# A change to a kernel

A Trainium2 kernel in raw Bass. Each change is traced through the code before it is run; then its result is given, and at the end why.

## The inputs

From the reference program:

~~~python
kernel_name = 'mk_sandwich_d1_jaxref_r4_c7c149'
~~~

The reference program's inputs, by name, type and shape:

~~~text
L0_attn_x: float32 [2, 4096, 256]
L0_attn_rms_w: float32 [256]
L0_attn_W_in: float32 [256, 1024]
L0_attn_conv_w: float32 [512, 1, 4]
L0_attn_conv_b: float32 [512]
L0_attn_W_x: float32 [512, 544]
L0_attn_W_dt: float32 [512, 512]
L0_attn_A_log: float32 [512, 16]
L0_attn_W_out: float32 [512, 256]
L0_ffn_router_w1: float32 [256, 128]
L0_ffn_router_w2: float32 [128, 16]
L0_ffn_w1: float32 [16, 256, 512]
L0_ffn_w2: float32 [16, 256, 512]
L0_ffn_w3: float32 [16, 512, 256]
~~~

## The kernel

This version passes the check below. Parts that the changes do not touch are left out, as marked.

~~~python
from contextlib import ExitStack
import concourse.bass as bass
from concourse import mybir
ALU = mybir.AluOpType
ACT = mybir.ActivationFunctionType
AX = mybir.AxisListType
F32 = mybir.dt.float32
U32 = mybir.dt.uint32
P = 128
T = 512
SUB = T // P
DM = 256
DI = 512
NS = 16
TAPS = 4
KC = DM // P
DC = DI // P
UNITS = 64
# ... lines 19 to 29 left out
EXPERT = 2 * KC * DFF + FC * DM
RING, ROOM = 11, 8
# ... lines 32 to 35 left out
REP_DMAS = 16 * 16
BC_DMAS = 4 * 16
PREP = dict(
# ... lines 39 to 49 stand in the diff
    act_lg=89, store_lg=90)
HEAD_AT = 30
EARLY = (2, 3, 4, 5, 10, 11, 12, 16, 27, 28, 29, 30, 31, 32, 33, 44, 45, 46, 47, 48, 49, 50, 51, 52)
# ... lines 53 to 56 left out
GATED_AT = 9
VECTOR_QUADS = (0, 2, 4, 6, 8, 10, 12, 13, 14, 15)
# ... lines 59 to 67 stand in the diff
    return sum(q < quad for q in quads)
def decay_bank(t):
# ... lines 70 to 78 left out
def expert_views(flat):
    one = KC * DFF
    return (flat[:, 0:one].rearrange("p (k f) -> p k f", k=KC), flat[:, one:2 * one].rearrange("p (k f) -> p k f", k=KC),
            flat[:, 2 * one:].rearrange("p (k f) -> p k f", k=FC))
def atleast(eng, sem, value):
    if isinstance(value, int) and value <= 0:
        return
    eng.wait_ge(sem, value)
def sandwich(nc, x, rms_w, W_in, conv_w, conv_b, W_x, W_dt, A_log, W_out, r_w1, r_w2, w1, w2, w3, out):
    B, S, _ = x.shape
# ... lines 89 to 99 left out
    with ExitStack() as whole:
# ... lines 101 to 104 left out
        ident = sb("ident", [P, P])
        mhalf = sb("mhalf", [P, 2 * SUB])
        sel = Selection()
        sel.segment = late_s // SEGS
        sel.width = width
        sel.room = sb("room", [P, ROOM * EXPERT])
        sel.xt = sb("xt", [P, SUB * DM])
        sel.lg = sel.xt[:, 0:sel.segment]
        sel.xnt = sb("xnt", [P, KC * T])
        sel.cand = sel.xnt[0:R, 0:width]
        sel.best = sb("best", [P, CAP])
        sel.place = sb("place", [P, CAP], U32)
        sel.placef = sb("placef", [P, CAP])
        sel.token = sb("token", [P, CAP], U32)
        sel.mass = sb("mass", [P, 1])
        sel.negm = sb("negm", [P, 1])
        sel.seg0 = sb("seg0", [P, 1])
        sel.second = sb("second", [P, 1])
        sel.first_row = sb("first_row", [P, 1])
        sel.ramp = sb("ramp", [R, R])
        sel.row_base = sb("row_base", [R, 1])
        sel.of_batch = sb("of_batch", [R, B])
        sel.pick = sb("pick", [R, E])
        sel.masses = sb("masses", [R, SEGS + 1])
        sel.d_wt = [sem(f"expert_loaded_{r}") for r in range(RING)]
        sel.d_cand, sel.d_mass, sel.d_last, sel.d_tab = (sem("candidates_loaded"), sem("masses_loaded"), sem("last_logits_loaded"),
                                                         sem("table_stored"))
        scan_layers(nc, sem, TILES, S, ident, mhalf, sel, xf, outf, rms_w, W_in, conv_w, conv_b, W_x, W_dt, A_log, W_out,
                    r_w1, r_w2, w1, w2, w3, hid_dram, acc_dram, lg_dram, bc_dram, tab_dram)
        experts(nc, sem, B, S, ident, mhalf, sel, outf, w1, w2, w3, hid_dram, acc_dram, tab_dram)
def scan_layers(nc, sem, TILES, S, ident, mhalf, sel, xf, outf, rms_w, W_in, conv_w, conv_b, W_x, W_dt, A_log, W_out,
                r_w1, r_w2, w1, w2, w3, hid_dram, acc_dram, lg_dram, bc_dram, tab_dram):
    with ExitStack() as ctx:
# ... lines 138 to 141 left out
        pa = ps("pa", [P, 3, T])
        pb = ps("pb", [P, 2, T])
        py = ps("py", [P, T])
        pp = ps("pp", [P, T])
        po = ps("po", [P, T])
        w_in = sb("w_in", [P, KC, 2 * DI])
        w_conv = sb("w_conv", [P, DC, TAPS, P])
        cw = sb("cw", [P, DC, TAPS])
        w_dtx = sb("w_dtx", [P, DC, DI])
# ... lines 151 to 162 left out
        xnt = sel.xnt[:].rearrange("p (k t) -> p k t", k=KC)
# ... lines 164 to 175 left out
        xs = sb("xs", [P, DC, T])
        gate = sb("gate", [P, 2, DC, T])
        bc = sb("bc", [4 * NS, T])
        du = sb("du", [P, DC, 2, T])
        rep = sel.room[:, 16 * T:32 * T].rearrange("p (c j k t) -> p c j k t", c=2, j=4, k=2)
# ... lines 181 to 196 left out
        logs = late[:].rearrange("p (c t) -> p c t", c=DC)
        wxs, wxt, wdt = h[:, 0], h[:, 1], h[:, 2]
        d_wx, d_win, d_conv, d_wdt, d_alog, d_wout, d_zero = (
# ... lines 200 to 204 left out
        s_arow, s_wxt, s_wxc, s_wp, s_wpc = (sem("a_spread"), sem("w_x_transposed"), sem("w_x_copied"),
# ... lines 206 to 212 left out
        s_pp, s_free = sem("prep_bank_full"), sem("prep_bank_free")
        s_xs, s_sg = sem("xs_ready"), sem("gate_ready")
        s_res, s_rese = sem("residual_product"), sem("residual_copied")
        d_bcs, d_crep, d_brep, s_brep = (sem("bc_stored"), sem("c_loaded"), sem("b_loaded"),
                                         [sem(f"b_spread_{n}") for n in range(len(SPREADS))])
        s_abs, s_sp, s_o1, s_ln, s_s, s_o2 = (sem("softplus_abs"), sem("softplus_exp"), sem("softplus_head"),
                                              sem("softplus_ln"), sem("softplus_sum"), sem("softplus_rest"))
        s_dt, s_u = sem("dt_ready"), sem("u_ready")
        d_rep = [sem(f"rep_loaded_{c}") for c in range(DC)]
        d_xo, s_wo, s_z, s_dp, s_pw2, s_nm2 = (sem("xo_loaded"), sem("out_product"), sem("z_ready"), sem("post_step"),
                                               sem("post_rstd"), sem("post_mean_scaled"))
        s_z2, s_x1, d_x1, s_hid, d_hid = (sem("z_normalised"), sem("x1_ready"), sem("x1_stored"), sem("hid_ready"),
                                          sem("hid_stored"))
        s_ht, s_hte, s_rh, s_raw, s_rs, s_w2, s_lg, d_lg = (
# ... lines 227 to 234 left out
        table = tab_dram.rearrange("(r c) o -> r (c o)", c=sel.width)
        def rows(i, par):
            if isinstance(i, int):
                return par * S + (i // 2) * T
            return (i - par) * (T // 2) + par * S
        def all_steps(eng, run):
            run(0, 0, False, False, True, True, True)
            run(1, 1, False, True, True, True, True)
            with eng.Fori(0, (TILES - 4) // 2) as k:
                run(2 * k + 2, 0, True, True, True, True, True)
# ... lines 245 to 249 left out
        with nc.Block() as block:
            @block.sync
            def _(sp):
                def settled(*values):
                    for value in values:
                        if not isinstance(value, int):
                            sp.compute_val(value)
                def load_x(i, par):
                    atleast(sp, s_pp, NU * (i - 1) + KC)
                    sp.dma_start(xt[:], xf[bass.ds(rows(i, par), T), :].rearrange("(s p) d -> p s d", p=P)).then_inc(d_x, 16)
                def load_xo(i, par):
                    atleast(sp, s_x1, i)
                    if isinstance(i, int) and i == 0:
# ... lines 263 to 285 stand in the diff
                                               NP * tile + made_by(POOL_QUADS, quad))
                            settled(ready, used, even, odd)
                            sp.wait_ge(s_dt, ready)
                            sp.wait_ge(s_u, ready)
# ... lines 290 to 296 stand in the diff
                    if t == POST["store_x1"]:
                        if not isinstance(j, int):
# ... lines 299 to 302 left out
                    if t == POST["store_hid"]:
                        if not isinstance(j, int):
                            sp.compute_val(rows(j, par) * (2 * DM) * 4)
                        sp.wait_ge(s_hid, j + 1)
                        sp.dma_start(hid_dram[bass.ds(rows(j, par), T), 0:DM].rearrange("(s p) d -> p s d", p=P), hid).then_inc(d_hid, 16)
                    if t == POST["store_lg"]:
                        col = (j // 2) * T if isinstance(j, int) else (j - par) * (T // 2)
# ... lines 310 to 315 left out
                        sp.dma_start(lg_dram[par * E:(par + 1) * E, bass.ds(col, T)], ht[0:E, 1, :]).then_inc(d_lg, 16)
                def step(i, par, has_late, has_prev, has_cur, has_next, has_second):
                    for t in range(UNITS):
# ... lines 319 to 332 left out
                        if has_cur and not has_next and t == EARLY_LOAD:
                            sp.wait_ge(d_lg, 16 * (TILES - 2))
                            sp.wait_ge(s_pp, NU * (TILES - 1) + KC)
# ... lines 336 to 357 left out
                sp.dma_start(w_in[:], W_in.rearrange("(c p) j -> p c j", p=P)).then_inc(d_win, 16)
                sp.dma_start(cb[:], conv_b.rearrange("(c p) -> p c", p=P), allow_slow_non_contiguous=True).then_inc(d_conv, 16)
                sp.dma_start(wxs, W_x[:, 0:DI].rearrange("(c p) j -> p c j", p=P)).then_inc(d_wx, 16)
                sp.dma_start(wdt, W_dt.rearrange("(c p) j -> p c j", p=P)).then_inc(d_wdt, 16)
                sp.dma_start(w_bc[:], W_x[:, DI:DI + 2 * NS].rearrange("(c p) j -> p c j", p=P)).then_inc(d_wdt, 16)
                sp.dma_start(a_nat[:], A_log.rearrange("(c p) n -> p c n", p=P)).then_inc(d_alog, 16)
                load_x(1, 1)
                sp.dma_start(w_out[:], W_out.rearrange("(c p) j -> p c j", p=P)).then_inc(d_wout, 16)
                sp.dma_start(rw1[:], r_w1.rearrange("(c p) j -> p c j", p=P)).then_inc(d_wout, 16)
# ... lines 367 to 373 stand in the diff
                for r in range(0, acc_dram.shape[0], T):
                    sp.dma_start(acc_dram[r:r + T, :].rearrange("(s p) d -> p s d", p=P),
# ... lines 376 to 378 left out
                sp.wait_ge(d_hid, 16 * TILES)
                sp.wait_ge(d_zero, 16 * (acc_dram.shape[0] // T))
            @block.tensor
            def _(pe):
                def sum_states(quad, i):
# ... lines 384 to 387 left out
                    for j in range(4):
                        mm = pe.matmul(py[32 * j:32 * j + 32, :], blk[:], h[:, quad % 4, j, :],
# ... lines 390 to 412 stand in the diff
                                for tap in (2 * n, 2 * n + 1):
                                    mm = pe.matmul(pp[:], w_conv[:, m, tap, :], xsp[:, m % 2, tap:tap + T],
# ... lines 415 to 431 stand in the diff
                                bank_free("bc")
                            for k in (2 * n, 2 * n + 1):
                                mm = pe.matmul(pp[32 * par:32 * par + 32, :], w_bc[:, k, :], xs[:, k, :], start=(k == 0),
                                               stop=(k == DC - 1), tile_position=(0, 32 * par))
# ... lines 436 to 442 stand in the diff
                                for k in (2 * n, 2 * n + 1):
                                    mm = pe.matmul(pp[:], w_dtx[:, k, c * P:(c + 1) * P], xs[:, k, :],
                                                   start=(k == 0), stop=(k == DC - 1))
# ... lines 446 to 452 stand in the diff
                            pe.matmul(pb[:, bank, :], sel_b[b:b + 32, g, :], bc[b:b + 32, :], start=True, stop=True,
                                      tile_position=(b, 0)).then_inc(s_brep[n], 1)
                def post(t, j, par, second):
                    for step in range(8):
                        if t == POST["pe_out"][step]:
# ... lines 458 to 463 left out
                            for n in range(2 * (step % 4), 2 * (step % 4) + 2):
                                s, k = 2 * half + n // DC, n % DC
                                mm = pe.matmul(po[:, (s % 2) * DM:(s % 2 + 1) * DM], gate[:, par, k, s * P:(s + 1) * P],
                                               w_out[:, k, :], start=(k == 0), stop=(k == DC - 1))
                            if step % 4 == 3:
                                mm.then_inc(s_wo, 1)
                    for k, at in enumerate(POST["pe_ht"]):
                        if t == at:
                            pe.wait_ge(s_hid, j + 1)
                            if k == 0:
                                pe.wait_ge(s_z, 2 * j + 2)
                                atleast(pe, s_lg, j)
                                if second:
                                    pe.wait_ge(s_dt, DC * (j + 3))
                            else:
                                pe.wait_ge(s_hte, 2 * j + 1)
                            for s in range(SUB):
                                mm = pe.transpose(po[:, s * P:(s + 1) * P], hid[:, s, k * P:(k + 1) * P], ident[:])
                            mm.then_inc(s_ht, 1)
                    for k in range(KC):
                        if t == POST["pe_w1"][k]:
                            if k == 0:
                                pe.wait_ge(s_hte, 2 * j + 2)
                            mm = pe.matmul(po[:], rw1[:, k, :], ht[:, k, :], start=(k == 0), stop=(k == KC - 1))
                            if k == KC - 1:
                                mm.then_inc(s_rh, 1)
                def logits(j, last):
# ... lines 491 to 495 left out
                    pe.matmul(po[0:E, :], rw2[:], ht[:, 0, :], start=True, stop=True).then_inc(s_w2, 1)
                def step(i, par, has_late, has_prev, has_cur, has_next, has_second):
                    for t in range(UNITS):
# ... lines 499 to 508 left out
                        if has_cur:
                            prep(UNITS + t, i, par)
                        if has_next:
                            prep(t, i + 1, 1 - par)
                        if has_second:
                            prep(t - UNITS, i + 2, par)
                        if has_prev:
# ... lines 516 to 545 stand in the diff
                            for r in range(4):
                                mm = pe.matmul(py[32 * r:32 * r + 32, 16 * j:16 * j + 16], ident[:, 32 * j:32 * j + 32],
# ... lines 548 to 559 stand in the diff
            def _(act):
                def head(t, i):
                    if t == 2:
# ... lines 563 to 565 left out
                        act.activation(var[:, 0:SUB], mv[:, :, 1], ACT.Identity, bias=eps[:, 0:1])
                        act.activation(var[:, SUB:], mv[:, :, 1], ACT.Identity, scale=1.0 + EPS, bias=eps[:, 1:2]).then_inc(s_st, 1)
                    if t == 11:
                        act.wait_ge(s_nm, i + 1)
                        for s in range(SUB):
                            ins = act.activation(xt[:, s, :], xt[:, s, :], ACT.Identity, scale=rs[:, SUB + s:SUB + s + 1],
# ... lines 572 to 634 stand in the diff
                            atleast(act, s_dt, DC * i + c)
                            act.activation(po[:], du[:, c, 1, :], ACT.Identity, bias=1.0).then_inc(s_s, 1)
                def post(t, j, par, second):
                    for n in range(2):
                        if t == POST["stats"][n] + 2:
# ... lines 640 to 642 left out
                            act.activation(var2[:], mv2[:, :, 1], ACT.Identity, bias=eps[:, 0:1]).then_inc(s_dp, 1)
                    if t == POST["z2"]:
                        act.wait_ge(s_nm2, 2 * j + 1)
                        for s in range(SUB):
                            ins = act.activation(z[:, s, :], z[:, s, :], ACT.Identity, scale=rs2[:, s:s + 1],
                                                 bias=nm2[:, s:s + 1])
                        ins.then_inc(s_z2, 1)
                    if t == POST["hid"]:
# ... lines 651 to 653 left out
                        if second:
                            act.wait_ge(s_o2, DC * (j + 3))
                        for s in range(SUB):
                            ins = act.activation(hid[:, s, :], z[:, s, :], ACT.Identity, scale=rs2[:, s:s + 1],
                                                 bias=nm2[:, s:s + 1])
                        ins.then_inc(s_hid, 1)
                    for k, at in enumerate(POST["act_ht"]):
                        if t == at:
                            act.wait_ge(s_ht, 2 * j + k + 1)
# ... lines 663 to 668 left out
                            act.copy(ht[:, k, :], po[:]).then_inc(s_hte, 1)
                    if t == POST["raw"]:
                        act.wait_ge(s_rh, j + 1)
                        act.copy(ht[:, 0, :], po[:]).then_inc(s_raw, 1)
# ... lines 673 to 675 left out
                    if t == POST["act_lg"]:
                        act.wait_ge(s_w2, j + 1)
                        act.copy(ht[0:E, 1, :], po[0:E, :]).then_inc(s_lg, 1)
                def save(quad, i, par):
                    act.wait_ge(s_scan, UNITS * i + 4 * quad + 4)
                    act.copy(carry[:, par, 4 * quad:4 * quad + 4], h[:, quad % 4, :, T - 1]).then_inc(s_carry, 1)
                def decays(t, i):
                    c = t // 16
                    if t % 16 == 0:
                        act.wait_ge(d_rep[c], REP_DMAS * (i + 1))
# ... lines 686 to 688 left out
                def step(i, par, has_late, has_prev, has_cur, has_next, has_second):
                    for t in range(UNITS):
# ... lines 691 to 710 left out
                        if has_prev and not has_cur and t == EARLY_EXP:
                            act.wait_ge(s_negm, 1)
                            act.activation(xs[:].rearrange("p c t -> p (c t)")[:, 0:sel.segment], sel.lg, ACT.Exp, bias=sel.negm[:],
                                           accum_out=sel.mass[:]).then_inc(s_mass, 1)
                act.wait_ge(s_const, 2)
                for t in range(UNITS - HEAD_AT):
# ... lines 717 to 738 stand in the diff
                    decays(t, 0)
                all_steps(act, step)
            @block.vector
            def _(v):
                def head(t, i):
# ... lines 744 to 748 left out
                    if t == 1:
                        v.wait_ge(s_st, 3 * i + 1)
                        v.memset(pad[:], 0)
                        for s in range(SUB):
# ... lines 753 to 770 stand in the diff
                    if at == 0:
                        for s in range(SUB):
                            ins = v.bn_stats(st2[:, s, :], src[:, s, :])
                        ins.then_inc(s_dp, 1)
                    if at == 1:
# ... lines 776 to 780 left out
                def post(t, j, par):
                    for half, at in enumerate(POST["dve_z"]):
# ... lines 783 to 803 left out
                def inputs(quad, i):
                    c, g = quad // 4, quad % 4
                    if g == 0:
                        v.wait_ge(d_rep[c], REP_DMAS * (i + 1))
# ... lines 808 to 813 left out
                    v.tensor_tensor(bq[:, quad % 2], rep[:, c % 2, :, 1, :],
                                    pb[:, pb_bank, :].unsqueeze(1).broadcast_to((P, 4, T)), ALU.mult).then_inc(s_bd, 1)
# ... lines 816 to 828 left out
                def gated(c, i, par):
                    v.wait_ge(s_sum, QUADS * i + 4 * c + 4)
                    v.wait_ge(s_sg, i + 1)
                    v.tensor_tensor(gate[:, par, c, :], py[:], gate[:, par, c, :], ALU.mult).then_inc(s_gate, 1)
# ... lines 833 to 858 left out
                def constants():
# ... lines 860 to 883 left out
                    v.tensor_tensor(sel.ramp[:], sel.ramp[:], ident[0:R, 0:R], ALU.mult).then_inc(s_pre, 1)
# ... lines 885 to 925 left out
                for c in range(DC):
                    for tap in range(TAPS):
                        ins = v.tensor_scalar(w_conv[:, c, tap, :], ident[:], cw[:, c, tap:tap + 1], None, ALU.mult)
                ins.then_inc(s_win, 1)
                v.wait_ge(s_id, 3)
                v.tensor_reduce(blk[:], ident[:].rearrange("p (k r) -> p r k", r=32), AX.X, ALU.add).then_inc(s_sel, 1)
                for g in range(4):
                    for b in range(2):
                        ins = v.tensor_copy(sel_b[32 * b:32 * b + 32, g, :].rearrange("p (r d) -> p r d", r=4),
                                            ident[32 * b:32 * b + 32, 32 * b + 4 * g:32 * b + 4 * g + 4].unsqueeze(2)
                                            .broadcast_to((2 * NS, 4, 32)))
                ins.then_inc(s_sel, 1)
# ... lines 938 to 944 stand in the diff
                all_steps(v, step)
            @block.gpsimd
            def _(pool):
                def head(t, i):
                    if t == 3:
                        pool.wait_ge(s_st, 3 * i + 3)
                        atleast(pool, s_xn, i)
                        atleast(pool, s_r1, i)
                        pool.tensor_tensor(rs[:], var[:], mhalf[:], ALU.pow).then_inc(s_pw, 1)
# ... lines 954 to 961 stand in the diff
                def post(t, j, par):
                    for n, at in enumerate(POST["pow"]):
                        if t == at:
# ... lines 965 to 975 left out
                def inputs(quad, i):
                    c, g = quad // 4, quad % 4
                    if g == 1:
                        pool.wait_ge(d_rep[c], REP_DMAS * (i + 1))
# ... lines 980 to 990 left out
                def step(i, par, has_late, has_prev, has_cur, has_next, has_second):
                    for t in range(UNITS):
# ... lines 993 to 1002 left out
                        if has_next:
                            prep(t, i + 1, 1 - par)
                        if has_second:
                            prep(t - UNITS, i + 2, par)
# ... lines 1007 to 1009 left out
                pool.memset(ident[:], 1.0).then_inc(s_id, 1)
                pool.wait_ge(s_id, 1)
                pool.affine_select(out=ident[:], in_=ident[:], compare_op=ALU.is_equal, fill=0.0, base=0,
                                   pattern=[[-1, P]], channel_multiplier=1).then_inc(s_id, 2)
                pool.wait_ge(s_const, 2)
                for t in range(UNITS - HEAD_AT):
# ... lines 1016 to 1022 stand in the diff
    GROUPS = ((0, 5), (5, 10), (10, 13), (13, 16))
    HALF = 10
# ... lines 1025 to 1027 left out
    with ExitStack() as ctx:
# ... lines 1029 to 1072 left out
        def weights(e):
            at = e % RING
            flat = sel.room[:, at * EXPERT:(at + 1) * EXPERT] if at < ROOM else more[:, at - ROOM, :]
            return expert_views(flat)
        with nc.Block() as block:
# ... lines 1078 to 1085 left out
            def _(v):
# ... lines 1087 to 1135 left out
                def statistics(g):
                    first, stop = GROUPS[g]
                    if g == 0:
                        v.tensor_copy(rowf[:], rowid[:]).then_inc(s_lose, 1)
                    v.wait_ge(d_cb[g], 16 * (stop - first))
# ... lines 1141 to 1143 left out
                    v.tensor_tensor(loser[:, first:stop], comb[:, first:stop, DM], above[:, first:stop], ALU.is_ge).then_inc(s_lose, 1)
# ... lines 1145 to 1149 left out
                    v.tensor_scalar(fvar[:, first:stop], fmv[:, first:stop, 1], EPS, None, ALU.add).then_inc(s_fv, 1)
                    v.wait_ge(s_lose, g + 2)
                    v.scalar_tensor_tensor(out=dest[:, first:stop], in0=loser[:, first:stop], scalar=float(2 * B * S),
                                           in1=rowf[:, first:stop], op0=ALU.mult, op1=ALU.add).then_inc(s_dest, 1)
                def mean(g):
                    first, stop = GROUPS[g]
                    v.wait_ge(s_fp, g + 1)
                    v.scalar_tensor_tensor(out=fnm[:, first:stop], in0=fmv[:, first:stop, 0], scalar=-1.0,
                                           in1=frs[:, first:stop], op0=ALU.mult, op1=ALU.mult).then_inc(s_fn, 1)
# ... lines 1159 to 1180 left out
            def _(act):
# ... lines 1182 to 1184 left out
                act.activation(tops[:], tops[:], ACT.Exp, bias=small[:, 0:1]).then_inc(s_kx, 1)
# ... lines 1186 to 1197 left out
                def normalised(g):
                    act.wait_ge(s_fn, g + 1)
                    for e in range(*GROUPS[g]):
                        act.activation(comb[:, e, 0:DM], comb[:, e, 0:DM], ACT.Identity, scale=frs[:, e:e + 1],
                                       bias=fnm[:, e:e + 1]).then_inc(s_fa, 1)
# ... lines 1203 to 1216 left out
            def _(pe):
# ... lines 1218 to 1220 left out
                def transposed(e):
# ... lines 1222 to 1224 left out
                    for k in range(KC):
                        mm = pe.transpose(pt[:, k * P:(k + 1) * P], taken[:, e, k * P:(k + 1) * P], ident[:])
# ... lines 1227 to 1332 left out
~~~

## The check

Each version is built for the chip and then run in the instruction-level simulator with its race detector on. The run must end, and the outputs must be finite and agree with the reference within bounds. A version can fail by a data race, a semaphore race, a deadlock, NaN or inf, wrong values, a read of memory that it has not written, or a refusal by the build. The simulator fills memory that was never written with NaN and refuses most reads of bytes that still belong to an earlier tile.

## Change 1, to the kernel above

~~~diff
--- before.py
+++ after.py
@@ -39,11 +39,27 @@
     pe_turn=(-16, -14), act_turn=(-15, -13),
     pe_in=(-13, -7, -1, 5), act_in=(-11, -5, 1, 7), pe_conv=((-10, -9), (-4, -3), (2, 3), (8, 9)),
     keep_in=(-9, -3, 3, 9), act_xs=(-7, -1, 5, 11), silu_x=13,
-    pe_bc=(14, 15), act_bc=17, store_bc=18, load_c=19, load_b=60, sel=(58, 55, 111, 115),
-    pe_dt=((18, 19), (24, 25), (31, 32), (37, 38)), abs=(21, 28, 34, 40), exp=(22, 29, 35, 41), o1=(23, 30, 36, 42),
+    pe_bc=(18, 19), act_bc=21, store_bc=22, load_c=23, load_b=60, sel=(58, 55, 111, 115),
+    pe_dt=((14, 15), (23, 24), (30, 31), (37, 38)), abs=(16, 26, 33, 40), exp=(17, 27, 34, 41), o1=(18, 28, 35, 42),
     pe_res=(27, 30, 33, 36), act_res=(29, 32, 35, 38), silu_g=84, keep_r=24,
-    ln=44, s=(46, 49, 52, 55), o2=(47, 50, 53, 56), o3=(48, 51, 54, 57), u=(49, 52, 55, 58), rep=(52, 63, 79, 95))
-FIRST_SLOT = PREP["pe_turn"][0]
+    ln=((44, 0, DC),), s=(46, 49, 52, 55), o2=(47, 50, 53, 56), o3=(48, 51, 54, 57), u=(49, 52, 55, 58), rep=(52, 63, 79, 95))
+FIRST = dict(
+    pe_turn=(-16, -14), act_turn=(-15, -13),
+    pe_in=(-13, -7, -1, 5), act_in=(-11, -5, 1, 7), pe_conv=((-10, -9), (-4, -3), (2, 3), (8, 9)),
+    keep_in=(-9, -3, 3, 9), act_xs=(-7, -1, 5, 11), silu_x=13,
+    pe_dt=((15, 16), (23, 24), (30, 31), (37, 38)), abs=(17, 25, 32, 39), exp=(18, 26, 33, 40), o1=(18, 27, 34, 41),
+    pe_bc=(19, 20), act_bc=21, store_bc=25, load_c=26, load_b=27, sel=(28, 29, 111, 115),
+    ln=((19, 0, 1), (27, 1, 2), (77, 2, DC)), s=(20, 28, 79, 82), o2=(21, 29, 80, 83), o3=(22, 30, 81, 84),
+    u=(23, 31, 82, 85), rep=(24, 40, 84, 95), pe_res=(66, 68, 70, 72), act_res=(67, 69, 71, 73), silu_g=84, keep_r=30)
+SECOND = dict(
+    pe_turn=(0, 2), act_turn=(1, 3),
+    pe_in=(4, 9, 14, 19), act_in=(6, 11, 16, 21), pe_conv=((7, 8), (12, 13), (17, 18), (22, 23)),
+    keep_in=(8, 13, 18, 23), act_xs=(9, 14, 19, 24), silu_x=28,
+    pe_dt=((29, 30), (35, 36), (39, 40), (42, 43)), abs=(31, 38, 41, 45), exp=(32, 39, 42, 45), o1=(33, 40, 43, 46),
+    pe_bc=(33, 34), act_bc=35, store_bc=36, load_c=37, load_b=60, sel=(58, 55, 111, 115),
+    ln=((36, 0, 1), (48, 1, DC)), s=(38, 50, 53, 56), o2=(39, 51, 54, 57), o3=(40, 52, 55, 58),
+    u=(41, 53, 56, 59), rep=(52, 63, 79, 95), pe_res=(22, 24, 26, 30), act_res=(23, 25, 27, 31), silu_g=84, keep_r=24)
+FIRST_SLOT = FIRST["pe_turn"][0]
 POST = dict(
     load=-13, pe_out=(10, 11, 12, 13, 16, 17, 19, 20), dve_z=(15, 22), stats=(24, 42), pow=(27, 45), z2=30, x1=32,
     store_x1=35, hid=57, store_hid=59, pe_ht=(60, 63), act_ht=(62, 65), pe_w1=(66, 67), raw=70, silu=84, pe_w2=87,
@@ -59,9 +75,17 @@
 POOL_QUADS = (1, 3, 5, 7, 9, 11)
 NV, NP = len(VECTOR_QUADS), len(POOL_QUADS)
 SPREADS = ((0, 0, 0, 15), (2, 1, 2, 14), (1, 0, 13, 12), (3, 0, 15, 13))
-USES = ([("turn", k) for k in range(KC)] + [(name, m) for m in range(DC) for name in ("in", "xs")] + [("bc", 0)]
-        + [("dt", c) for c in range(DC)])
+USES = ([("turn", k) for k in range(KC)] + [(name, m) for m in range(DC) for name in ("in", "xs")]
+        + [("dt", 0), ("bc", 0)] + [("dt", c) for c in range(1, DC)])
 NU = len(USES)
+def slots(i):
+    if isinstance(i, int) and i < 2:
+        return (FIRST, SECOND)[i]
+    return PREP
+def logarithms(i, c):
+    if isinstance(i, int) and i < 2:
+        return ((1, 2, 3, 3), (4, 5, 5, 5))[i][c]
+    return i + 4
 def use(name, k=0):
     return USES.index((name, k))
 def made_by(quads, quad):
@@ -263,23 +287,24 @@
                         sp.wait_ge(sel.d_tab, 16)
                     sp.dma_start(xo[:], xf[bass.ds(rows(i, par), T), :].rearrange("(s p) d -> p s d", p=P)).then_inc(d_xo, 16)
                 def prep(t, i, par):
-                    if t == PREP["store_bc"]:
+                    at_slots = slots(i)
+                    if t == at_slots["store_bc"]:
                         sp.wait_ge(s_free, NU * i + use("bc") + 1)
                         sp.dma_start(bc_dram[par].rearrange("w g r t -> (w g r) t"), bc[32 * par:32 * par + 32, :]).then_inc(d_bcs, 16)
-                    if t == PREP["load_c"]:
+                    if t == at_slots["load_c"]:
                         settled(16 * (i + 1), QUADS * (i - 1))
                         sp.wait_ge(d_bcs, 16 * (i + 1))
                         atleast(sp, s_hc, QUADS * (i - 1))
                         for r in range(4):
                             sp.dma_start(c_rep[32 * r:32 * r + 32, par],
                                          bc_dram[par, 1, :, r, :].unsqueeze(0).broadcast_to((32, 4, T))).then_inc(d_crep, 16)
-                    if t == PREP["load_b"]:
+                    if t == at_slots["load_b"]:
                         atleast(sp, s_bp, NP * i)
                         for r in range(4):
                             sp.dma_start(b_rep[32 * r:32 * r + 32],
                                          bc_dram[par, 0, 1::2, r, :].unsqueeze(0).broadcast_to((32, 2, T))).then_inc(d_brep, 16)
                     for c in range(DC):
-                        if t == PREP["rep"][c]:
+                        if t == at_slots["rep"][c]:
                             ready = DC * i + c + 1
                             tile, quad = (i - 1, 4 * (c + 2) + 4) if c < 2 else (i, 4 * (c - 2) + 4)
                             used, even, odd = (UNITS * tile + 4 * quad, NV * tile + made_by(VECTOR_QUADS, quad),
@@ -290,7 +315,7 @@
                             atleast(sp, s_exp, used)
                             atleast(sp, s_bd, even)
                             atleast(sp, s_bp, odd)
-                            for r in range(4):
+                            for r in range(2 if isinstance(i, int) and i == 0 and c == 0 else 4):
                                 for j in range(4):
                                     sp.dma_start(rep[32 * r:32 * r + 32, c % 2, j], du[32 * j:32 * j + 32, c]).then_inc(d_rep[c], 16)
                 def post(t, j, par):
@@ -367,7 +392,6 @@
                 sp.dma_start(rw2[:], r_w2).then_inc(d_wout, 16)
                 for t in range(FIRST_SLOT, UNITS):
                     prep(t, 0, 0)
-                    prep(t - UNITS, 1, 1)
                 sp.wait_ge(s_late, 1)
                 sp.dma_start(table[:, SEGS * CAP:], late_u).then_inc(sel.d_tab, 16)
                 sp.wait_ge(s_zero, 1)
@@ -390,23 +414,24 @@
                                        start=(g == 0), stop=(g == 3), tile_position=(0, 32 * j))
                     mm.then_inc(s_sum, 1)
                 def prep(t, i, par):
+                    at_slots = slots(i)
                     def bank_free(name, k=0):
                         atleast(pe, s_free, NU * i + use(name, k))
                     for k in range(KC):
-                        if t == PREP["pe_turn"][k]:
+                        if t == at_slots["pe_turn"][k]:
                             pe.wait_ge(s_xn, i + 1)
                             bank_free("turn", k)
                             for s in range(SUB):
                                 mm = pe.transpose(pp[:, s * P:(s + 1) * P], xt[:, s, k * P:(k + 1) * P], ident[:])
                             mm.then_inc(s_pp, 1)
                     for m in range(DC):
-                        if t == PREP["pe_in"][m]:
+                        if t == at_slots["pe_in"][m]:
                             bank_free("in", m)
                             for k in range(KC):
                                 mm = pe.matmul(pp[:], w_in[:, k, m * P:(m + 1) * P], xnt[:, k, :],
                                                start=(k == 0), stop=(k == KC - 1))
                             mm.then_inc(s_pp, 1)
-                        for n, at in enumerate(PREP["pe_conv"][m]):
+                        for n, at in enumerate(at_slots["pe_conv"][m]):
                             if t == at:
                                 if n == 0:
                                     bank_free("xs", m)
@@ -415,17 +440,19 @@
                                                    start=(tap == 0), stop=(tap == TAPS - 1))
                                 if n == 1:
                                     mm.then_inc(s_pp, 1)
-                        if t == PREP["pe_res"][m]:
+                        if t == at_slots["pe_res"][m]:
                             if m == 0:
                                 atleast(pe, s_z, 2 * (i - 1))
                                 atleast(pe, s_lg, i - 2)
+                                if isinstance(i, int) and i < 2:
+                                    pe.wait_ge(s_dt, (2, DC)[i])
                             else:
                                 pe.wait_ge(s_rese, DC * i + m)
                             for k in range(KC):
                                 mm = pe.matmul(po[:], w_in[:, k, DI + m * P:DI + (m + 1) * P], xnt[:, k, :],
                                                start=(k == 0), stop=(k == KC - 1))
                             mm.then_inc(s_res, 1)
-                    for n, at in enumerate(PREP["pe_bc"]):
+                    for n, at in enumerate(at_slots["pe_bc"]):
                         if t == at:
                             if n == 0:
                                 pe.wait_ge(s_xs, i + 1)
@@ -436,7 +463,7 @@
                             if n == 1:
                                 mm.then_inc(s_pp, 1)
                     for c in range(DC):
-                        for n, at in enumerate(PREP["pe_dt"][c]):
+                        for n, at in enumerate(at_slots["pe_dt"][c]):
                             if t == at:
                                 if n == 0:
                                     bank_free("dt", c)
@@ -446,7 +473,7 @@
                                 if n == 1:
                                     mm.then_inc(s_pp, 1)
                     for n, (g, bank, quad, before) in enumerate(SPREADS):
-                        if t == PREP["sel"][n]:
+                        if t == at_slots["sel"][n]:
                             pe.wait_ge(s_free, NU * i + use("bc") + 1)
                             atleast(pe, s_bd, NV * (i - 1 if before > quad else i) + made_by(VECTOR_QUADS, before + 1))
                             b = 32 * par
@@ -516,30 +543,32 @@
                             post(t, i - 1, 1 - par, has_next)
                 pe.wait_ge(s_id, 3)
                 for t in range(FIRST_SLOT, UNITS):
-                    if t == PREP["pe_in"][0]:
+                    if t == FIRST["pe_in"][0]:
                         pe.wait_ge(s_win, 1)
-                    if t == PREP["pe_conv"][0][0]:
+                    if t == FIRST["pe_conv"][0][0]:
                         pe.wait_ge(s_win, 2)
-                        pe.wait_ge(d_wx, 16)
-                    for j in range(DC):
-                        if t == PREP["pe_conv"][j // 2][1] + 1:
-                            if j >= 2:
-                                pe.wait_ge(s_wxc, j - 1)
-                            for k in range(DC):
-                                mm = pe.transpose(pa[:, j % 2, k * P:(k + 1) * P], wxs[:, k, j * P:(j + 1) * P], ident[:])
-                            mm.then_inc(s_wxt, 1)
-                    for k in range(DC):
-                        if t == PREP["pe_conv"][2 + k // 2][1] + 1:
-                            if k == 0:
+                    for n in range(2 * DC):
+                        if t == FIRST["pe_in"][n // 2] + (1, 5)[n % 2]:
+                            if n == 0:
+                                pe.wait_ge(d_wx, 16)
+                            if n == DC:
                                 pe.wait_ge(d_wdt, 32)
                                 pe.wait_ge(s_wxc, DC)
-                            if k >= 2:
-                                pe.wait_ge(s_wpc, k - 1)
-                            for j in range(DC):
-                                mm = pe.matmul(pb[:, k % 2, :], wxt[:, j, k * P:(k + 1) * P], wdt[:, j, :],
-                                               start=(j == 0), stop=(j == DC - 1))
-                            mm.then_inc(s_wp, 1)
-                    if t == PREP["pe_bc"][0]:
+                            if n < DC:
+                                if n >= 2:
+                                    pe.wait_ge(s_wxc, n - 1)
+                                for k in range(DC):
+                                    mm = pe.transpose(pa[:, n % 2, k * P:(k + 1) * P], wxs[:, k, n * P:(n + 1) * P], ident[:])
+                                mm.then_inc(s_wxt, 1)
+                            else:
+                                k = n - DC
+                                if k >= 2:
+                                    pe.wait_ge(s_wpc, k - 1)
+                                for j in range(DC):
+                                    mm = pe.matmul(pb[:, k % 2, :], wxt[:, j, k * P:(k + 1) * P], wdt[:, j, :],
+                                                   start=(j == 0), stop=(j == DC - 1))
+                                mm.then_inc(s_wp, 1)
+                    if t == FIRST["pe_bc"][0]:
                         pe.wait_ge(s_nega, 1)
                         pe.wait_ge(s_sel, 1)
                         for j in range(4):
@@ -548,12 +577,11 @@
                                                a_nat[:].rearrange("p c (g r) -> p r c g", r=4)[:, r],
                                                start=True, stop=True, tile_position=(0, 32 * r))
                         mm.then_inc(s_arow, 1)
-                    if t == PREP["pe_dt"][0][0]:
+                    if t == FIRST["pe_dt"][0][0]:
                         pe.wait_ge(s_wpc, DC)
-                    if t == PREP["sel"][1]:
+                    if t == FIRST["sel"][0]:
                         pe.wait_ge(s_sel, 2)
                     prep(t, 0, 0)
-                    prep(t - UNITS, 1, 1)
                 pe.wait_ge(d_wout, 48)
                 all_steps(pe, step)
             @block.scalar
@@ -572,63 +600,73 @@
                                                  bias=nm[:, s:s + 1])
                         ins.then_inc(s_xn, 1)
                 def prep(t, i, par):
+                    at_slots = slots(i)
                     def filled(name, k=0):
                         act.wait_ge(s_pp, NU * i + use(name, k) + 1)
                         return pp[:]
                     for k in range(KC):
-                        if t == PREP["act_turn"][k]:
+                        if t == at_slots["act_turn"][k]:
                             full = filled("turn", k)
                             act.copy(xnt[:, k, :], full).then_inc(s_free, 1)
                     for m in range(DC):
-                        if t == PREP["act_in"][m]:
+                        if t == at_slots["act_in"][m]:
                             full = filled("in", m)
                             if m == 0:
                                 atleast(act, s_halo, DC * (i - 1))
                             act.copy(xsp[:, m % 2, 0:HALO], halo[:, par, m])
                             act.copy(xsp[:, m % 2, HALO:], full).then_inc(s_free, 1)
-                        if t == PREP["keep_in"][m]:
+                        if t == at_slots["keep_in"][m]:
                             act.wait_ge(s_free, NU * i + use("in", m) + 1)
                             act.copy(halo[:, par, m], xsp[:, m % 2, T:]).then_inc(s_halo, 1)
-                        if t == PREP["act_xs"][m]:
+                        if t == at_slots["act_xs"][m]:
                             full = filled("xs", m)
                             atleast(act, s_u, DC * (i - 1) + m + 1)
                             act.activation(xs[:, m, :], full, ACT.Identity, bias=cb[:, m:m + 1]).then_inc(s_free, 1)
-                        if t == PREP["act_res"][m]:
+                        if t == at_slots["act_res"][m]:
                             act.wait_ge(s_res, DC * i + m + 1)
                             if m == 0:
                                 atleast(act, s_wo, 2 * (i - 1))
                             act.copy(gate[:, par, m, :], po[:]).then_inc(s_rese, 1)
-                    if t == PREP["silu_x"]:
+                    if t == at_slots["silu_x"]:
                         act.wait_ge(s_free, NU * i + use("xs", DC - 1) + 1)
                         act.activation(xs[:], xs[:], ACT.Silu).then_inc(s_xs, 1)
-                    if t == PREP["silu_g"]:
+                    if t == at_slots["silu_g"]:
                         act.wait_ge(s_rese, DC * i + DC)
                         act.activation(gate[:, par], gate[:, par], ACT.Silu).then_inc(s_sg, 1)
-                    if t == PREP["act_bc"]:
+                    if t == at_slots["act_bc"]:
                         act.wait_ge(s_pp, NU * i + use("bc") + 1)
                         atleast(act, d_bcs, 16 * i)
                         for n in range(len(SPREADS)):
                             atleast(act, s_brep[n], i - 1)
                         act.copy(bc[32 * par:32 * par + 32, :], pp[32 * par:32 * par + 32, :]).then_inc(s_free, 1)
-                    if t == PREP["keep_r"]:
+                    if t == at_slots["keep_r"]:
                         atleast(act, s_z, 2 * (i - 1))
                         act.copy(r1[:, par, :], rs[:, 0:SUB]).then_inc(s_r1, 1)
                     for c in range(DC):
-                        if t == PREP["abs"][c]:
+                        if t == at_slots["abs"][c]:
                             full = filled("dt", c)
                             atleast(act, d_rep[c], REP_DMAS * i)
                             act.activation(du[:, c, 1, :], full, ACT.Abs).then_inc(s_abs, 1)
-                        if t == PREP["exp"][c]:
+                        if t == at_slots["exp"][c]:
                             act.wait_ge(s_abs, DC * i + c + 1)
                             act.activation(du[:, c, 1, :], du[:, c, 1, :], ACT.Exp, scale=-1.0).then_inc(s_sp, 1)
-                    if t == PREP["ln"]:
-                        act.wait_ge(s_sp, DC * i + DC)
-                        atleast(act, d_hid, 16 * (i - 2))
-                        atleast(act, s_ht, 2 * (i - 2))
-                        atleast(act, d_lg, 16 * (i - 2))
-                        act.activation(logs, du[:, :, 1, :], ACT.Ln, bias=1.0).then_inc(s_ln, 1)
+                    if isinstance(i, int) and i == 0 and t == at_slots["rep"][0]:
+                        act.wait_ge(s_dt, 1)
+                        act.wait_ge(s_u, 1)
+                        for r in (2, 3):
+                            for j in range(4):
+                                act.dma_start(rep[32 * r:32 * r + 32, 0, j], du[32 * j:32 * j + 32, 0]).then_inc(d_rep[0], 16)
+                    for at, first, stop in at_slots["ln"]:
+                        if t == at:
+                            act.wait_ge(s_sp, DC * i + stop)
+                            if isinstance(i, int) and i == 1:
+                                act.wait_ge(s_o2, DC)
+                            atleast(act, d_hid, 16 * (i - 2))
+                            atleast(act, s_ht, 2 * (i - 2))
+                            atleast(act, d_lg, 16 * (i - 2))
+                            act.activation(logs[:, first:stop], du[:, first:stop, 1, :], ACT.Ln, bias=1.0).then_inc(s_ln, 1)
                     for c in range(DC):
-                        if t == PREP["s"][c]:
+                        if t == at_slots["s"][c]:
                             if c == 0:
                                 atleast(act, s_z, 2 * (i - 1))
                                 atleast(act, s_lg, i - 2)
@@ -717,22 +755,21 @@
                     head(t, 0)
                 act.wait_ge(d_conv, 32)
                 for t in range(FIRST_SLOT, UNITS):
-                    for j in range(DC):
-                        if t == PREP["pe_conv"][j // 2][1] + 2:
-                            act.wait_ge(s_wxt, 1 + j)
-                            act.copy(wxt[:, j, :], pa[:, j % 2, :]).then_inc(s_wxc, 1)
-                    for k in range(DC):
-                        if t == PREP["pe_conv"][2 + k // 2][1] + 2:
-                            act.wait_ge(s_wp, 1 + k)
-                            act.copy(w_dtx[:, k, :], pb[:, k % 2, :]).then_inc(s_wpc, 1)
-                    if t == PREP["silu_x"] + 1:
+                    for n in range(2 * DC):
+                        if t == (FIRST["silu_x"] + 1 if n == 2 * DC - 1 else FIRST["pe_in"][n // 2] + (3, 7)[n % 2]):
+                            if n < DC:
+                                act.wait_ge(s_wxt, 1 + n)
+                                act.copy(wxt[:, n, :], pa[:, n % 2, :]).then_inc(s_wxc, 1)
+                            else:
+                                act.wait_ge(s_wp, 1 + n - DC)
+                                act.copy(w_dtx[:, n - DC, :], pb[:, n % 2, :]).then_inc(s_wpc, 1)
+                    if t == FIRST["pe_in"][0] + 4:
                         act.wait_ge(d_alog, 16)
                         act.activation(a_nat[:], a_nat[:], ACT.Exp).then_inc(s_nega, 1)
-                    if t == PREP["act_bc"] + 1:
+                    if t == FIRST["act_bc"] + 1:
                         act.wait_ge(s_arow, 1)
                         act.activation(neg_a[:], py[:, 0:UNITS], ACT.Identity, scale=-1.0).then_inc(s_nega, 1)
                     prep(t, 0, 0)
-                    prep(t - UNITS, 1, 1)
                     head(t - HEAD_AT, 1)
                 act.wait_ge(s_nega, 2)
                 for t in range(AHEAD):
@@ -753,18 +790,19 @@
                             ins = v.bn_aggr(mv[:, s, :], st[:, s, :])
                         ins.then_inc(s_st, 1)
                 def prep(t, i, par):
+                    at_slots = slots(i)
                     for c in range(DC):
                         n = DC * i + c
-                        if t == PREP["o1"][c]:
+                        if t == at_slots["o1"][c]:
                             v.wait_ge(s_sp, n + 1)
                             v.scalar_tensor_tensor(out=du[:, c, 0, :], in0=pp[:], scalar=0.0, in1=du[:, c, 1, :],
                                                    op0=ALU.max, op1=ALU.add).then_inc(s_free, 1)
-                        if t == PREP["o2"][c]:
+                        if t == at_slots["o2"][c]:
                             v.wait_ge(s_s, n + 1)
-                            v.wait_ge(s_ln, i + 1)
+                            v.wait_ge(s_ln, logarithms(i, c))
                             v.scalar_tensor_tensor(out=po[:], in0=po[:], scalar=-1.0, in1=logs[:, c, :],
                                                    op0=ALU.add, op1=ALU.subtract).then_inc(s_o2, 1)
-                        if t == PREP["o3"][c]:
+                        if t == at_slots["o3"][c]:
                             v.wait_ge(s_o2, n + 1)
                             v.tensor_tensor(du[:, c, 0, :], du[:, c, 0, :], po[:], ALU.subtract).then_inc(s_dt, 1)
                 def stats(src, base, j, at):
@@ -938,7 +976,6 @@
                 constants()
                 for t in range(FIRST_SLOT, UNITS):
                     prep(t, 0, 0)
-                    prep(t - UNITS, 1, 1)
                     head(t - HEAD_AT, 1)
                 v.wait_ge(s_const, 3)
                 inputs(0, 0)
@@ -954,8 +991,9 @@
                         pool.wait_ge(s_pw, i + 1)
                         pool.tensor_tensor(nm[:], mean[:], rs[:, SUB:], ALU.mult).then_inc(s_nm, 1)
                 def prep(t, i, par):
+                    at_slots = slots(i)
                     for c in range(DC):
-                        if t == PREP["u"][c]:
+                        if t == at_slots["u"][c]:
                             pool.wait_ge(s_dt, DC * i + c + 1)
                             pool.wait_ge(s_xs, i + 1)
                             pool.tensor_tensor(du[:, c, 1, :], du[:, c, 0, :], xs[:, c, :], ALU.mult).then_inc(s_u, 1)
@@ -1016,7 +1054,6 @@
                     head(t, 0)
                 for t in range(FIRST_SLOT, UNITS):
                     prep(t, 0, 0)
-                    prep(t - UNITS, 1, 1)
                     head(t - HEAD_AT, 1)
                 all_steps(pool, step)
 def experts(nc, sem, B, S, ident, mhalf, sel, outf, w1, w2, w3, hid_dram, acc_dram, tab_dram):
~~~

### Trace

1. Hunks in order.
- H1: PREP slots move; new tables FIRST and SECOND; `ln` becomes tuples; FIRST_SLOT comes from FIRST.
- H2: `USES` puts ("dt", 0) before ("bc", 0); `slots(i)` and `logarithms(i, c)` are new. Touches bank pp, s_pp, s_free, s_ln.
- H3: SP `prep` uses `at_slots`; for tile 0, c = 0 it issues 8 of the 16 rep DMAs.
- H4, and its like on each engine: the prologue call `prep(t - UNITS, 1, 1)` goes.
- H5: PE `prep` uses `at_slots`; for tiles 0 and 1 `pe_res` waits on s_dt (bank po).
- H6: the PE prologue for w_x and w_dt (pa, pb, s_wxt, s_wxc, s_wp, s_wpc) is re-timed.
- H7: ACT `prep` issues the other 8 rep DMAs; the logarithm is split over s_ln.
- H8: the ACT prologue copies are re-timed.
- H9: DVE waits `logarithms(i, c)`; Pool uses `at_slots`.

2. s_ln counts. FIRST has 3 entries, SECOND has 2, PREP has 1. After tile 0 the count is 3 and after tile 1 it is 5; tile 2 brings 6. `logarithms` gives (1,2,3,3), (4,5,5,5) and then i + 4, which is 6 for i = 2. Each o2 therefore waits for the entry that covers its c. The counts agree.

3. Rep DMAs of tile 0. SP issues r = 0, 1 (8 DMAs) and ACT issues r = 2, 3 (8 DMAs), 16 each on d_rep[0], so 256 = REP_DMAS. Destinations `rep[32 * r:...]` are disjoint. ACT waits `act.wait_ge(s_dt, 1)` and `act.wait_ge(s_u, 1)`, so du[:, 0] is complete. SP's further waits for tile −1 have value −16 and below or at zero, so nothing is lost by omitting them on ACT. Consumers wait for the full 256, and the Trainium skill's page on DMA says only the full count means the data landed. Closed.

4. Does ACT hang at t = 24 on s_u? Tile 0, c = 0: pe_dt 15/16, abs 17, exp 18, o1 18, ln 19, s 20, o2 21, o3 22, u 23, then the DMAs at 24. Every producer sits at an earlier unit on its own queue, or on another engine. No cycle appears.

5. Bank pp order. Indices: turn 0 and 1, in/xs 2 to 9, dt0 = 10, bc = 11, dt1 = 12, NU = 15. PE order in FIRST is dt0 (15, 16), bc (19, 20), dt1 (23, 24); SECOND is 29/30, 33/34, 35/36; PREP is 14/15, 18/19, 23/24. The s_pp order matches `USES` in all three. bc waits s_free >= 15i + 11, which the DVE `o1` of dt0 brings. The bank is handed over correctly.

6. What waits came with the old order? The pe_bc branch has, at n == 0, `pe.wait_ge(s_xs, i + 1)` followed by `bank_free("bc")`. The pe_dt branch has, at n == 0, only `bank_free("dt", c)`; the next line is already the loop `for k in (2 * n, 2 * n + 1):` with `xs[:, k, :]` as the moving operand. The old hunk lines 436 to 442 are all printed, and 443 follows in the listing, so no wait is hidden between them. Formerly bc preceded every dt on the PE queue, so its s_xs wait covered dt0 too. Now dt0 goes first.

7. Does `bank_free("dt", 0)` cover the Silu? It waits s_free >= 15i + 10. The tenth increment is from `act.activation(xs[:, m, :], full, ACT.Identity, bias=cb[:, m:m + 1]).then_inc(s_free, 1)` with m = 3, which writes the value before the Silu. The Silu itself, `act.activation(xs[:], xs[:], ACT.Silu).then_inc(s_xs, 1)`, comes afterwards, waits for that same s_free value, and increments only s_xs. So the wait that frees PE is the same one that starts the Silu.

8. Tile 0: does the prologue close it? Before dt0 at t = 15 PE executes `pe.wait_ge(s_wpc, DC)`. The fourth s_wpc increment is on the ACT copy for n = 7 at t = silu_x + 1 = 14, behind the Silu at 13 on ACT's strict FIFO queue. Tile 0 is thereby ordered.

9. Tile 1, SECOND: act_xs[3] at 24, Silu at 28, pe_dt[0] at 29 and 30. The PE waits near it: `pe_res` m = 2 at 26 waits s_rese >= 4 + 2 and m = 3 at 30 waits s_rese >= 4 + 3; the latter is raised by act_res[2] at 27, before the Silu at 28. The wait on s_dt >= 4 concerns tile 0. None of the printed waits lies past the Silu. With s_free at 15 + 10 = 25, PE may stream xs[:, 0..1, :] while ACT rewrites all of xs. Unit numbers are positions in each queue, not times, so 28 before 29 orders nothing across engines.

10. Middle tile, PREP, i = 2 or later: act_xs[3] at 11, Silu at 13, pe_dt[0] at 14 and 15; s_xs is first waited for at 18. The same gap recurs. Lines 499 to 508 of the PE step and 458 to 463 of `post` are left out; the verdict takes no position on them beyond noting that the matmul's own branch has lost its order.

11. Remaining places. FIRST s/o2/o3 of c = 2, 3 at 79 to 84 against pe_res at 66 to 72 on po: pe_res m = 0 waits s_dt >= 2, which covers c = 0, 1, and act_res[3] at 73 is ahead of s[2] at 79 on ACT. Tile 1's pe_res waits s_dt >= 4, covering tile 0's last o3 at 84 (unit 20 of step 0) before 22. Tile 1's ln waits `s_o2, DC`, so logs is not overwritten early. act_xs of tile 1 waits s_u >= m + 1, tile 0's u at 82 and 85 being units 18 and 21. No second fault shows.

12. The prologue's pa and pb chain: transposes n = 0..3 alternate two pa banks, with n >= 2 waiting s_wxc >= n − 1; products do likewise on s_wpc, after s_wxc >= 4. The reads follow their writers.

13. Weighing: the read of xs by dt0 from tile 1 on is unordered with the in-place Silu. Stale, pre-Silu operands would give finite wrong numbers, but the detector is expected to meet the conflicting accesses to the xs buffer first. Forecast: a data race between TensorE's dt0 matmul and ScalarE's Silu.

Verdict before the run: it fails with a data race (chance of passing: 6 in 100).

### Result

The version failed with a data race.

~~~text
RaceCondition: Single-core race (core 0)
WRITE(xnt) without proper synchronization with prior op READ(xnt) which is PE instruction #107, but this WRITE is only synchronized with PE instructions through #106.
Prior Instruction I-1070 :  PE Matmult wait:S[dt_ready]>=2 out=[dt.float32@po_set:[[512, 128], [1, 512]]] in=[dt.float32@xnt_set:[[1024, 128], [1, 512]], dt.float32@w_in_set+512:[[2048, 128], [1, 128]]] start_tensor_calc=True stop_tensor_calc=False tile_size=(128, 128) tile_position=(0, 0) 
Current Instruction I-2635 : ACT TensorCopy wait:S[prep_bank_full]>=16 out=[dt.float32@xnt_set:[[1024, 128], [1, 512]]] in=[dt.float32@pp_set:[[512, 128], [1, 512]]]  update:S[prep_bank_free]++1
~~~

## Trying a fix

The PE read is the first residual matmul of tile 0: `dt_ready` >= 2 is the new wait for i = 0, and w_in offset 512 is DI with m = 0, k = 0. The ACT write is tile 1's copy of turn 0, since `prep_bank_full` >= 16 is NU + 0 + 1. `FIRST` puts `pe_res` at 66 to 72, units 2 to 8 of step 0, while `SECOND` puts `pe_turn` at 0 and `act_turn` at 1. The only `xnt` can therefore be overwritten before tile 0's residual products read it. A wait alone cannot save this order: all four products must precede tile 1's first transpose on PE. Moving `pe_res` and `act_res` ahead of unit 64 does so and leaves `SECOND` alone. Separately, trace steps 6 to 10 found that dt0 lacks a wait on `s_xs`; it needs one.

~~~diff
--- before.py
+++ after.py
@@ -51,5 +51,5 @@
     pe_bc=(19, 20), act_bc=21, store_bc=25, load_c=26, load_b=27, sel=(28, 29, 111, 115),
     ln=((19, 0, 1), (27, 1, 2), (77, 2, DC)), s=(20, 28, 79, 82), o2=(21, 29, 80, 83), o3=(22, 30, 81, 84),
-    u=(23, 31, 82, 85), rep=(24, 40, 84, 95), pe_res=(66, 68, 70, 72), act_res=(67, 69, 71, 73), silu_g=84, keep_r=30)
+    u=(23, 31, 82, 85), rep=(24, 40, 84, 95), pe_res=(42, 44, 46, 48), act_res=(43, 45, 47, 49), silu_g=84, keep_r=30)
 SECOND = dict(
     pe_turn=(0, 2), act_turn=(1, 3),
@@ -468,4 +468,6 @@
                                 if n == 0:
                                     bank_free("dt", c)
+                                    if c == 0:
+                                        pe.wait_ge(s_xs, i + 1)
                                 for k in (2 * n, 2 * n + 1):
                                     mm = pe.matmul(pp[:], w_dtx[:, k, c * P:(c + 1) * P], xs[:, k, :],
~~~

PE now issues tile 0's residual products before tile 1's transposes, so the count of 16 also covers the xnt reads. On po, the wait for `s_dt` >= 2 closes c = 0, 1, and `act_res` at 49 precedes `s` at 79. The Silu slot precedes dt0 in all three tables, so the new wait should not deadlock. The semaphore totals stay the same. The remaining risk is a hidden fault in the re-timed prologue or in left-out lines. Chance of passing: 77 in 100.

The patched version passed the check.

The pass confirms that with `pe_res` at 42 to 48 the `xnt` reads are ordered before tile 1's copy (the patched version was not run on a chip). It is a cure, and gives up the late slots of tile 0's residual products. "All four products must precede tile 1's first transpose on PE" is too strong: they have to be ordered before ACT's first copy into `xnt`. The `s_xs` wait was not tested alone.

## Why change 1 failed

The rule is that a refill of the single `xnt` is safe only when it is ordered after the last read of the old tile. Here the copy's wait for `s_pp` >= 16 covers PE work up to tile 1's turn 0 and nothing after it. In the first kernel tile 0's `pe_res` at 27 to 36 preceded tile 1's turn, at -16 + 64 = 48, on the PE queue.

A chip would compute wrong values. By the code, `m` = 1 waits `s_rese` >= 1, raised by `act_res[0]` at unit 3, behind the copy at unit 1 on ACT, which the Trainium skill's page on TensorE makes strict FIFO. The residual products `m` = 1 to 3 would read tile 1's values, at the least in `xnt[:, 0]` (not run).

The trace in hindsight. The forecast of a data race was right, but by a wrong cause: `xs` against the Silu, where the message names `xnt`. Step 11 came closest; it traced po and `s_dt` for the moved `pe_res` but never who rewrites `xnt`. Its "No second fault shows" is false. So is step 13's "expected to meet the conflicting accesses to the xs buffer first": the report falls at units 1 and 2 of step 0, while tile 1's dt0 stands at 29.

The numbers of steps 2 to 10 recount correctly. The `xs` gap was not run alone, so neither result settles it, and steps 9 and 10 leave unprinted PE lines open. The patched version closes it with `pe.wait_ge(s_xs, i + 1)` at `c == 0` before dt0.

To carry over. When a change moves reads of a shared buffer into a later unit and re-times the next tile's refill, check that the refill is still ordered after the last read: either the read is a compute instruction that precedes, on the reader's queue, the compute instruction whose semaphore releases the refill, or another wait or an explicit drain before the refill covers the read without closing a cycle of waits.
